# A change to a kernel

A Trainium2 kernel in raw Bass. Each change is traced through the code before it is run; then its result is given, and at the end why.

## The inputs

From the reference program:

~~~python
kernel_name = 'mk_seq_postln_d1_jaxref_r4_c45933'
_drawn_inputs = setup_inputs
def setup_inputs(seed: int=0):
    np.random.seed(seed)
    _w = jnp.asarray
    def _L0_attn_setup():
        import jax, jax.numpy as jnp
        import numpy as np
        K_FACTOR = 0.5
        key = jax.random.key(seed)
        k1, k2, k3, k4 = jax.random.split(key, 4)
        B, S, H, I = (1, 512, 1024, 2752)
        x = jax.random.normal(k1, (B, S, H), dtype=jnp.float32)
        w_gate = jax.random.normal(k2, (I, H), dtype=jnp.float32) * 0.02
        w_up = jax.random.normal(k3, (I, H), dtype=jnp.float32) * 0.02
        w_down = jax.random.normal(k4, (H, I), dtype=jnp.float32) * 0.02
        return {'x': x, 'w_gate': w_gate, 'w_up': w_up, 'w_down': w_down}
    _L0_attn_in = _L0_attn_setup()
    def _L0_ffn_setup():
        import jax, jax.numpy as jnp
        import numpy as np
        LORA_SCALING = 1.0 / 2.0
        def _qlora_linear(x, wq, A, B):
            w = jnp.tile(wq, (1, 4))
            base = x @ w.T
            lora = x @ A.T @ B.T
            return base + lora * LORA_SCALING
        key = jax.random.key(seed)
        ks = jax.random.split(key, 10)
        d, h, r = (1024, 2752, 2)
        return {'x': jax.random.normal(ks[0], (16, 1, d), dtype=jnp.float32), 'w1q': jax.random.normal(ks[1], (h, d // 4), dtype=jnp.float32) * 0.02, 'a1': jax.random.normal(ks[2], (r, d), dtype=jnp.float32) * 0.02, 'b1': jax.random.normal(ks[3], (h, r), dtype=jnp.float32) * 0.02, 'w3q': jax.random.normal(ks[4], (h, d // 4), dtype=jnp.float32) * 0.02, 'a3': jax.random.normal(ks[5], (r, d), dtype=jnp.float32) * 0.02, 'b3': jax.random.normal(ks[6], (h, r), dtype=jnp.float32) * 0.02, 'w2q': jax.random.normal(ks[7], (d, h // 4), dtype=jnp.float32) * 0.02, 'a2': jax.random.normal(ks[8], (r, h), dtype=jnp.float32) * 0.02, 'b2': jax.random.normal(ks[9], (d, r), dtype=jnp.float32) * 0.02}
    _L0_ffn_in = _L0_ffn_setup()
    _d = {'L0_attn_x': _L0_attn_in['x'], 'L0_attn_w_gate': _L0_attn_in['w_gate'], 'L0_attn_w_up': _L0_attn_in['w_up'], 'L0_attn_w_down': _L0_attn_in['w_down'], 'L0_ffn_w1q': _L0_ffn_in['w1q'], 'L0_ffn_a1': _L0_ffn_in['a1'], 'L0_ffn_b1': _L0_ffn_in['b1'], 'L0_ffn_w3q': _L0_ffn_in['w3q'], 'L0_ffn_a3': _L0_ffn_in['a3'], 'L0_ffn_b3': _L0_ffn_in['b3'], 'L0_ffn_w2q': _L0_ffn_in['w2q'], 'L0_ffn_a2': _L0_ffn_in['a2'], 'L0_ffn_b2': _L0_ffn_in['b2']}
    _x0 = _d['L0_attn_x']
    _d['L0_attn_x'] = jax.random.normal(jax.random.fold_in(jax.random.key(seed), 1), (2, 1024, 1024), dtype=_x0.dtype)
    del _x0
    return _d
def setup_inputs(seed=0):
    import zlib
    import numpy as np
    out = dict(_drawn_inputs(seed))
    spreads = {}
    factors = {'L0_ffn_a1': 8.0,
     'L0_ffn_b1': 8.0,
     'L0_ffn_a3': 8.0,
     'L0_ffn_b3': 8.0,
     'L0_ffn_a2': 8.0,
     'L0_ffn_b2': 8.0}
    for name, (base, spread) in spreads.items():
        noise = np.random.default_rng([zlib.crc32(name.encode()), seed]).standard_normal(out[name].shape)
        drawn = base * np.exp(spread * noise) if base else spread * noise
        out[name] = jnp.asarray(drawn.astype(out[name].dtype))
    for name, factor in factors.items():
        out[name] = (out[name] * factor).astype(out[name].dtype)
    return out
~~~

## The kernel

This version passes the check below. Parts that the changes do not touch are left out, as marked.

~~~python
from contextlib import ExitStack
import concourse.bass as bass
from concourse import mybir
F32 = mybir.dt.float32
F32R = mybir.dt.float32r
I8 = mybir.dt.int8
I16 = mybir.dt.int16
I32 = mybir.dt.int32
ALU = mybir.AluOpType
ACT = mybir.ActivationFunctionType
AX = mybir.AxisListType
RMAX = bass.bass_isa.ReduceOp.max
P = 128
TOK, H, I = 2048, 1024, 2752
TB = 512
NB = TOK // TB
NT = TB // P
KH = H // P
CW = 344
NJ = I // CW
KEEP_FROM = I // 2
NC = -(-I // P)
# ... lines 23 to 26 left out
EPS = 1e-5
NG, ND, NU = NJ * KH // 2, 2 * NC, NJ * KH // 2
USED0, USEDB = NG + NU, NG + ND + NU
Q4 = 4
HQ = H // Q4
KQ = HQ // P
IQ = I // Q4
CQ = -(-IQ // P)
LASTQ = IQ - (CQ - 1) * P
R = 2
LORA = 0.5
STEPS = CQ * Q4
LR = 96
NW2, NW13 = 2 * CQ, 4 * CQ
USED2 = USED0 + USEDB * (NB - 1) + ND
def rows_in(c):
    return P if c < NC - 1 else LASTC
def rows_of(c):
    return P if c < CQ - 1 else LASTQ
class Steps:
    def __init__(self, eng, sem):
        self.eng, self.sem, self.base, self.n, self.outer = eng, sem, 0, 0, []
# ... lines 49 to 52 left out
    def done(self):
        self.eng.wait_ge(self.sem, self.base + self.n)
# ... lines 55 to 57 left out
    def loop(self, i, per):
        self.outer.append((self.base, self.n))
        self.base, self.n = self.base + self.n + i * per, 0
    def end(self, per, count):
        assert self.n == per, (self.n, per)
        base, n = self.outer.pop()
        self.base, self.n = base, n + per * count
def program(nc, xT, xtok, wg, wu, wd, w13, w13t, w2, a13, a2, b1, b3, b2, out):
    x1 = nc.dram_tensor("x1", (NB, P, NT, H), F32, kind="Internal").ap()
    with ExitStack() as ctx:
# ... lines 68 to 74 left out
        at = {"next": start}
        def sb(name, shape, dt, size, offset=None):
            n = size
            for d in shape[1:]:
                n *= d
            o = at["next"] if offset is None else offset
            if offset is None:
                at["next"] = -(-(o + n) // 32) * 32
                assert at["next"] <= start + room, (name, at["next"] - start)
            at[name] = o
            return nc.alloc_sbuf_tensor_at(name, shape, dt, offset=o)
        v = sb("v", [P, NT, I], F32, 4)
        hTh = sb("hTh", [P, NC, TB], F32R, 4)
        hTl = sb("hTl", [P, NC, TB], F32R, 4)
        xTh = sb("xTh", [P, KH, TB], F32R, 4)
        xTl = sb("xTl", [P, KH, TB], F32R, 4)
        wh = sb("wh", [P, 8 * CW], F32R, 4)
        wl = sb("wl", [P, 8 * CW], F32R, 4)
        x_in_place = sb("x_in_place", [P, KH, TB], F32, 4, offset=at["xTl"])
        w_in_place = sb("w_in_place", [P, 8 * CW], F32, 4, offset=at["wl"])
# ... lines 95 to 121 left out
        mv = sb("mv", [P, NT, 2], F32, 4)
        ve = sb("ve", [P, NT], F32, 4)
        mhalf = sb("mhalf", [P, NT], F32, 4)
        rstd = sb("rstd", [P, NT], F32, 4)
        nbias = sb("nbias", [P, NT], F32, 4)
        over = {"at": at["v"]}
        def put(name, shape, dt):
            n = 4
            for d in shape[1:]:
                n *= d
            o = over["at"]
            over["at"] = -(-(o + n) // 32) * 32
            return sb(name, shape, dt, 4, offset=o)
        w2h = put("w2h", [P, CQ, H], F32R)
        b13 = put("b13", [P, I], F32R)
        b2s = put("b2s", [P, H], F32R)
        a2s = put("a2s", [P, Q4, CQ, 2 * R], F32R)
        a2raw = put("a2raw", [P, Q4, CQ, R], F32)
        a13s = put("a13s", [P, KH, 2 * R], F32)
        keep = put("keep", [P, 2], F32)
        t2s = put("t2s", [P, TB], F32R)
        assert over["at"] <= at["hTh"]
        over["at"] = at["xTh"]
        w2l = put("w2l", [P, CQ, H], F32R)
        w2_in_place = sb("w2_in_place", [P, CQ, H], F32, 4, offset=at["w2l"])
# ... lines 147 to 174 stand in the diff
        assert over["at"] <= at["junkd"]
        banks = [bank(f"bank{i}") for i in range(8)]
        raw_in = [sem(f"raw_in{i}") for i in range(4)]
        x_raw = [sem(f"x_raw{i}") for i in range(KH)]
        x_hi, x_lo = sem("x_hi"), sem("x_lo")
        w2_raw = [sem(f"w2_raw{i}") for i in range(NW2)]
        w2_hi, w2_lo = sem("w2_hi"), sem("w2_lo")
        hi_done, lo_done, pe_used = sem("hi_done"), sem("lo_done"), sem("pe_used")
        g_done, g_freed = sem("g_done"), sem("g_freed")
        u_done, u_freed = sem("u_done"), sem("u_freed")
        t_done, t_hi, t_lo = sem("t_done"), sem("t_hi"), sem("t_lo")
# ... lines 186 to 188 left out
        x_in, ve_ready, rstd_ready, nb_ready, norm_done, x1_out = (
            sem("x_in"), sem("ve_ready"), sem("rstd_ready"), sem("nb_ready"), sem("norm_done"), sem("x1_out"))
        xa_in = [sem(f"xa_in{i}") for i in range(2)]
        small_in, b_zero, b_in, b_ready, a_ready, keep_ready = (
            sem("small_in"), sem("b_zero"), sem("b_in"), sem("b_ready"), sem("a_ready"), sem("keep_ready"))
# ... lines 194 to 198 left out
        qh_done, ql_done, e_done, e_evac, y_in, out_done = (
            sem("qh_done"), sem("ql_done"), sem("e_done"), sem("e_evac"), sem("y_in"), sem("out_done"))
        passed_dve, passed_pool, passed_pe, passed_sp = (
            sem("passed_dve"), sem("passed_pool"), sem("passed_pe"), sem("passed_sp"))
# ... lines 203 to 208 stand in the diff
            return 4 * base + 16 * (i // 4) + 16
        def free_g(i, b, first):
            return (used_base(b, first) + i - 4 + 1) if (i >= 4 or not first) else None
        def free_d(i, base):
            return base + i - 4 + 1
        def free_u(i, base, first):
            if first or i >= 4:
# ... lines 216 to 218 left out
        def _(sp):
            def load(slot, dst, src, free):
                if free is not None:
                    sp.wait_ge(pe_used, free)
                sp.sem_inc(passed_sp, 1)
                sp.dma_start(dst, src).then_inc(raw_in[slot], 16)
# ... lines 225 to 228 left out
            def load_head(b, base, first):
                for i in range(4):
                    for k in (2 * i, 2 * i + 1):
                        if not first:
                            sp.wait_ge(pe_used, base - 4 + i + 1)
                        sp.sem_inc(passed_sp, 1)
# ... lines 235 to 237 left out
            def load_gu(w, base):
                with sp.Fori(0, NJ // 2 - 1) as jj:
                    for i in range(4, 12):
                        load_gu_piece(w, 2 * jj + i // 4, i, base + 8 * jj + i - 3)
                for i in range(NG - 4, NG):
                    load_gu_piece(w, NJ - 1, i, base + i - 3)
            def load_u(base, first):
# ... lines 245 to 258 stand in the diff
            def x_tiles(b1, used):
                sp.wait_ge(pe_used, used)
                sp.sem_inc(passed_sp, 1)
                sp.dma_start(y[:, :, :], xtok[bass.ds(b1, 1), :, :, :].rearrange("o p t h -> (o p) t h"))\
                    .then_inc(x_in, 16)
# ... lines 264 to 266 left out
            with sp.Fori(1, NB) as b:
# ... lines 268 to 270 left out
                load_d(base + NG)
                x_tiles(b - 1, base + NG + 16)
                load_u(base + NG + ND, False)
            def load_w2():
                for d in range(NW2):
# ... lines 276 to 299 stand in the diff
                    sp.dma_start(xa[:, t % 2, :], x1[bass.ds(b, 1), :, t, :].rearrange("o p h -> (o p) h"))\
                        .then_inc(xa_in[t % 2], 16)
            def load_13(b, chunks):
                base = USED2 + NW13 * b
                for c in chunks:
                    first = isinstance(b, int) and b == 0
                    for i in range(4):
# ... lines 307 to 318 stand in the diff
            def load_y(b):
                sp.wait_ge(x1_out, 16 * NT * NB)
                if isinstance(b, int) and b == 0:
                    pass
                else:
                    sp.wait_ge(out_done, 16 * NT * b)
# ... lines 325 to 333 stand in the diff
                load_xa(b)
                load_13(b, range(1, CQ))
                load_y(b)
            sp.wait_ge(out_done, 16 * NT * NB)
        @block.gpsimd
        def _(pool):
            nc.gpsimd.memset(ident[:], 0.0).then_inc(pool_s, 1)
            pool.wait_ge(pool_s, 1)
            nc.gpsimd.affine_select(out=ident[:], in_=ident[:], compare_op=ALU.not_equal, fill=1.0, base=0,
                                    pattern=[[-1, P]], channel_multiplier=1).then_inc(consts, 1)
            nc.gpsimd.iota(iota8[:], pattern=[[1, 8]], base=0, channel_multiplier=0,
                           allow_small_or_imprecise_dtypes=True).then_inc(consts, 1)
            nc.gpsimd.memset(mhalf[:], -0.5).then_inc(pool_s, 1)
            pool.wait_ge(pool_s, 2)
            def less(hi, lo, landed, done):
                nc.gpsimd.tensor_tensor(lo, landed, hi.bitcast(F32), ALU.subtract).then_inc(done, 1)
            def low(n, hi, lo, landed):
                pool.wait_ge(hi_done, n + 1)
                less(hi, lo, landed, lo_done)
# ... lines 353 to 367 left out
            def low_d(base):
                def one(n, d, rows):
                    s = slice((d % 4) * 512, (d % 4 + 1) * 512)
                    low(n, wh[0:rows, s], wl[0:rows, s], w_in_place[0:rows, s])
                for d in range(4):
                    one(base + d, d, rows_in(NC - 1 - d // 2))
                with pool.Fori(1, ND // 4) as g:
                    for d in range(4):
                        one(base + 4 * g + d, d, P)
            def flagged(b):
                pool.wait_ge(bad_ready, b + 1)
                pool.sem_inc(passed_pool, 1)
                nc.gpsimd.partition_all_reduce(flag[:, 0:1], bad[:, 0:1], P, RMAX).then_inc(flag_ready, 1)
            def inv_std(b1):
                pool.wait_ge(ve_ready, b1 + 1)
                nc.gpsimd.tensor_tensor(rstd[:], ve[:], mhalf[:], ALU.pow).then_inc(rstd_ready, 1)
# ... lines 384 to 391 left out
            with pool.Fori(1, NB) as b:
                base = used_base(b, False)
                low_head(b, base)
                low_gu(base, 4)
                low_d(base + NG)
                flagged(b)
                base_u = base + NG + ND
                for i in range(4):
# ... lines 400 to 421 stand in the diff
            def steps_2(b, last):
                def low_h(m):
                    rows = rows_of(m // Q4)
                    pool.wait_ge(hh_done, STEPS * b + m + 1)
                    nc.gpsimd.tensor_tensor(h2l[0:rows, m % 2, :], h2[0:rows, m % 2, :],
                                            h2h[0:rows, m % 2, :].bitcast(F32), ALU.subtract).then_inc(hl_done, 1)
                def low_q(c):
                    rows = rows_of(c)
                    pool.wait_ge(qh_done, CQ * b + c + 1)
                    nc.gpsimd.tensor_tensor(hql[0:rows, c, :], fold[0:rows, :], hqh[0:rows, c, :].bitcast(F32),
                                            ALU.subtract).then_inc(ql_done, 1)
                for m in range(STEPS):
                    c, q = m // Q4, m % Q4
                    if c < CQ - 1:
                        low_13(b, c + 1, q)
                    elif not last:
                        low_13(b + 1, 0, q)
                    if m:
# ... lines 440 to 452 stand in the diff
        def _(act):
            st = Steps(act, act_s)
            def high(count, slot, hi, piece):
                act.wait_ge(raw_in[slot], count)
                nc.scalar.copy(hi, piece).then_inc(hi_done, 1)
# ... lines 458 to 464 left out
            def head(b, base, i):
                for k in (2 * i, 2 * i + 1):
                    act.wait_ge(x_raw[k], 16 * b + 16)
                    nc.scalar.copy(xTh[:, k, :], x_in_place[:, k, :]).then_inc(x_hi, 1)
                high_gu_piece(landed(base, i), i)
            def evac(b, j, p, base):
                for t in range(NT):
                    if t < NT - 1:
                        act.wait_ge(g_done, 3 * NJ * b + 3 * j + t + 1)
                    else:
                        act.wait_ge(pe_used, base + 4 * j + 4)
# ... lines 476 to 494 left out
            def search(b, piece):
                for r in range(ROUNDS):
                    act.wait_ge(probe, ROUNDS * b + r + 1)
                    for t in (2, 3):
                        for h in range(2):
                            st.done()
                            ins = nc.scalar.activation(junka[:, :], v[:, t, h * (I // 2):(h + 1) * (I // 2)], ACT.Sign,
                                                       bias=negt[:, t:t + 1], accum_out=ssum[:, t - 2, h:h + 1])
# ... lines 503 to 506 left out
                    act.sem_inc(signs, 1)
                    piece()
            def turned(b, j, p):
                for m, c in enumerate(SETS[j]):
                    act.wait_ge(t_done, NC * b + c + 1)
                    if c == YC and not (isinstance(b, int) and b == 0):
                        act.wait_ge(x1_out, 16 * NT * b)
                    rows = rows_in(c)
                    nc.scalar.copy(hTh[0:rows, c, :], banks[4 * p + m][0:rows, :]).then_inc(t_hi, 1)
            def up(b, base, given, behind, other=None):
                for i in range(given, 4):
                    high_gu_piece(landed(base, i), i)
                for j in range(NJ):
                    for i in range(4):
# ... lines 521 to 525 left out
                        elif n >= given:
                            high_gu_piece(landed(base, n), n)
                    if j == 2 and other is not None:
                        other()
# ... lines 530 to 541 stand in the diff
            for i in range(4):
                high_gu_piece(landed(NG, i), i)
            evac(0, NJ - 1, 1, 0)
# ... lines 545 to 558 left out
            with act.Fori(1, NB - 1) as b:
                st.loop(b - 1, 4 * ROUNDS)
                block_1(b, lambda i: head(b + 1, used_base(b + 1, False), i))
                st.end(4 * ROUNDS, NB - 2)
            last_d = used_base(NB, False)
            block_1(NB - 1, lambda i: high_d(last_d, i) if i < 3 else None)
# ... lines 565 to 576 stand in the diff
            def turned_x(b, t):
                act.wait_ge(x1t_done, NT * b + t + 1)
                if not (isinstance(b, int) and b == 0 and t == 0):
                    act.wait_ge(t1_done, NT * b + t)
                    act.wait_ge(l_fold, NT * b + t)
# ... lines 582 to 588 stand in the diff
                    if m >= 2:
                        act.wait_ge(t2_done, STEPS * b + m - 1)
                    nc.scalar.copy(h2h[0:rows, m % 2, :], h2[0:rows, m % 2, :]).then_inc(hh_done, 1)
                def high_q(c):
                    rows = rows_of(c)
                    act.wait_ge(f_done, CQ * b + c + 1)
                    nc.scalar.copy(hqh[0:rows, c, :], fold[0:rows, :]).then_inc(qh_done, 1)
                for m in range(STEPS):
                    c, q = m // Q4, m % Q4
                    if c < CQ - 1:
                        high_13(b, c + 1, q)
                    elif not last:
                        high_13(b + 1, 0, q)
                    rows = rows_of(c)
                    act.wait_ge(gg_done, STEPS * b + m + 1)
                    if m >= 2:
                        act.wait_ge(h_done, STEPS * b + m - 1)
                    nc.scalar.activation(sg[0:rows, m % 2, :], banks[2 * (m % 2)][0:rows, :], ACT.Silu).then_inc(s_done, 1)
                    if m:
# ... lines 608 to 628 stand in the diff
            st = Steps(dve, dve_s)
            es = Steps(dve, exact_s)
            EXACT = 2 + 31 * (5 + NT) + NT + 1 + NT * (1 + 7 * NJ)
            V = nc.vector
            dve.sem_inc(g_freed, 8)
            dve.sem_inc(u_freed, 8)
# ... lines 635 to 650 left out
            def say_probe():
                st.done()
                V.tensor_scalar(negt[:], tc[:, 0, :], -1.0, None, ALU.mult).then_inc(probe, 1)
# ... lines 654 to 772 left out
            def take_down(b1, used):
                dve.wait_ge(x_in, 16 * (b1 + 1))
                for n in range(2):
                    for t in range(NT):
                        if t < NT - 1:
                            dve.wait_ge(d_done, 6 * b1 + 3 * n + t + 1)
                        else:
                            dve.wait_ge(pe_used, used + ND - 1 + n)
# ... lines 781 to 795 stand in the diff
                                       op1=ALU.mult).then_inc(nb_ready, 1)
            def masked(b, j):
                for t in range(NT):
                    s, g = v[:, t, j * CW:(j + 1) * CW], sgn[:, t, j * CW:(j + 1) * CW]
                    st.done()
                    step(V.scalar_tensor_tensor(out=s, in0=s, scalar=tc[:, 0, t:t + 1], in1=s, op0=ALU.is_ge,
# ... lines 802 to 804 left out
            def take_up(b, used, bias=None):
                masked(b, 0)
                for j in range(NJ):
                    for t in range(NT):
# ... lines 809 to 812 left out
                        else:
                            dve.wait_ge(pe_used, used + 4 * j + 4)
                        V.tensor_tensor(s, banks[4 * (j % 2) + t][:, 0:CW], s, ALU.mult).then_inc(u_freed, 1)
# ... lines 816 to 819 left out
                    for m, c in enumerate(SETS[j]):
                        rows = rows_in(c)
                        dve.wait_ge(t_hi, NC * b + c + 1)
                        V.tensor_tensor(hTl[0:rows, c, :], banks[4 * (j % 2) + m][0:rows, :],
                                        hTh[0:rows, c, :].bitcast(F32), ALU.subtract).then_inc(t_lo, 1)
# ... lines 825 to 827 left out
            n0 = st.n
# ... lines 829 to 831 left out
            per = st.n - n0 + 3 * NT
            with dve.Fori(1, NB) as b:
                st.loop(b - 1, per)
                es.loop(b - 1, EXACT)
                one(b)
# ... lines 837 to 846 stand in the diff
                step(V.tensor_copy(a2s[p_, :, c_, 0:R], a2raw[p_, :, c_, :]))
            st.done()
            for p_, c_ in A2:
# ... lines 850 to 855 stand in the diff
                    dve.wait_ge(uu_done, STEPS * b)
                st.done()
                V.tensor_reduce(xf[:], x1T[:, :, :].rearrange("p (q h) t -> p h t q", q=Q4), AX.X, ALU.add)\
                    .then_inc(l_fold, 1)
                dve.wait_ge(l_fold, NT * b + t + 1)
                tt = slice(t * P, (t + 1) * P)
# ... lines 862 to 864 left out
            def low_rank_x(b):
# ... lines 866 to 876 left out
                dve.sem_inc(l_ready, 1)
            def steps_2(b):
                for m in range(STEPS):
                    c, q = m // Q4, m % Q4
                    rows = rows_of(c)
                    dve.wait_ge(uu_done, STEPS * b + m + 1)
                    dve.wait_ge(s_done, STEPS * b + m + 1)
                    if m >= 2:
                        dve.wait_ge(hl_done, STEPS * b + m - 1)
                    st.done()
                    V.tensor_tensor(h2[0:rows, m % 2, :], banks[2 * (m % 2) + 1][0:rows, :], sg[0:rows, m % 2, :],
                                    ALU.mult).then_inc(h_done, 1)
                    dve.wait_ge(h_done, STEPS * b + m + 1)
                    if q == 1:
                        if c:
                            dve.wait_ge(ql_done, CQ * b + c)
                        step(V.tensor_tensor(fold[0:rows, :], h2[0:rows, 0, :], h2[0:rows, 1, :], ALU.add))
                    elif q > 1:
                        st.done()
                        ins = V.tensor_tensor(fold[0:rows, :], fold[0:rows, :], h2[0:rows, m % 2, :], ALU.add)
                        if q == 3:
                            ins.then_inc(f_done, 1)
# ... lines 899 to 904 stand in the diff
                step(V.tensor_copy(t2s[0:n, :], banks[4][0:n, :]))
                step(V.tensor_copy(t2s[64:64 + n, :], banks[4][0:n, :]))
                st.done()
                V.tensor_tensor(t2s[32:32 + n, :], banks[4][0:n, :], t2s[0:n, :].bitcast(F32), ALU.subtract)\
                    .then_inc(t2_ready, 1)
            def take_out(b, t):
                if t == 0:
                    dve.wait_ge(y_in, 16 * (b + 1))
                for n in range(2):
                    dve.wait_ge(e_done, 2 * NT * b + 2 * t + n + 1)
                    s = y[:, t, n * 512:(n + 1) * 512]
                    V.tensor_tensor(s, banks[2 * (t % 2) + n][:, :], s, ALU.add).then_inc(e_evac, 1)
            dve.wait_ge(keep_ready, 5)
# ... lines 918 to 932 stand in the diff
                    fold_x(b + 1, t)
# ... lines 934 to 942 stand in the diff
                take_out(NB - 1, t)
            dve.wait_ge(e_evac, 2 * NT * NB)
            norm_sums(2 * NB - 1)
            norm_bias(2 * NB - 1)
        @block.tensor
        def _(pe):
# ... lines 949 to 953 left out
            def chunk(b, base, jj, q, done, first_waits, inside=None, takes_x=False):
                for i in range(4):
# ... lines 956 to 968 left out
                    ins.then_inc(pe_used, 1)
                    if i == 2 and inside is not None:
                        inside()
            def turn(b, j, p):
                pe.wait_ge(u_freed, 8 + 4 * NJ * b + 4 * (j + 1))
                pe.sem_inc(passed_pe, 1)
                for m, c in enumerate(SETS[j]):
# ... lines 976 to 979 left out
                    ins.then_inc(t_done, 1)
            def turned(b, j):
                pe.wait_ge(t_lo, NC * b + SETS[j][-1] + 1)
                pe.sem_inc(passed_pe, 1)
# ... lines 984 to 1053 left out
            def steps_2(b):
                base = USED2 + NW13 * b
                pe.wait_ge(l_ready, b + 1)
                def low_h(m, frees):
# ... lines 1058 to 1063 left out
                    if frees:
                        i1.then_inc(pe_used, 4)
                    nc.tensor.matmul(banks[4][0:2 * R, :], w, h2l[0:rows, m % 2, :], start=False,
                                     stop=m == STEPS - 1).then_inc(t2_done, 1)
                for m in range(STEPS):
                    c, q = m // Q4, m % Q4
                    rows = rows_of(c)
                    if q == 0:
                        pe.wait_ge(lo_done, base + 4 * c + 4)
                        pe.sem_inc(passed_pe, 1)
                    for i, (low_x, done) in enumerate(((lg, gg_done), (lu, uu_done))):
                        dst = banks[2 * (m % 2) + i][0:rows, :]
                        if m >= 2:
                            pe.wait_ge((s_done, h_done)[i], STEPS * b + m - 1)
                            pe.sem_inc(passed_pe, 1)
# ... lines 1079 to 1082 left out
                        nc.tensor.matmul(dst, b13[0:LR, mm], low_x[0:LR, :], start=False, stop=True).then_inc(done, 1)
# ... lines 1084 to 1087 left out
            def down_2(b, t):
                if t == 0:
                    pe.wait_ge(ql_done, CQ * (b + 1))
                    pe.sem_inc(passed_pe, 1)
                elif t >= 2:
                    pe.wait_ge(e_evac, 2 * NT * b + 2 * (t - 1))
                    pe.sem_inc(passed_pe, 1)
                tt = slice(t * P, (t + 1) * P)
                for n in range(2):
                    dst, w = banks[2 * (t % 2) + n][:, :], slice(n * 512, (n + 1) * 512)
# ... lines 1098 to 1101 left out
                    if t == 0 and n == 0:
                        pe.wait_ge(t2_ready, b + 1)
                        pe.sem_inc(passed_pe, 1)
                    nc.tensor.matmul(dst, t2s[0:LR, tt], b2s[0:LR, w], start=False, stop=True).then_inc(e_done, 1)
            pe.wait_ge(small_in, 16 * 9)
            pe.wait_ge(d_evac, 8 * NB)
            for t in range(NT):
                turn_x(0, t)
                low_rank(0, t)
            pe.wait_ge(b_ready, 4)
# ... lines 1112 to 1123 stand in the diff
def kernel(L0_attn_x, L0_attn_w_gate, L0_attn_w_up, L0_attn_w_down, L0_ffn_w1q, L0_ffn_a1, L0_ffn_b1, L0_ffn_w3q,
           L0_ffn_a3, L0_ffn_b3, L0_ffn_w2q, L0_ffn_a2, L0_ffn_b2):
    import numpy as np
    import concourse.bacc as bacc
    from concourse.bass_utils import run_bass_kernel_spmd as run
    x = np.asarray(L0_attn_x).reshape(TOK, H)
# ... lines 1130 to 1138 left out
    a13 = np.concatenate([np.asarray(L0_ffn_a1), np.asarray(L0_ffn_a3)]).reshape(2 * R, KH, P)
# ... lines 1140 to 1151 left out
~~~

## The check

Each version is built for the chip and then run in the instruction-level simulator with its race detector on. The run must end, and the outputs must be finite and agree with the reference within bounds. A version can fail by a data race, a semaphore race, a deadlock, NaN or inf, wrong values, a read of memory that it has not written, or a refusal by the build. The simulator fills memory that was never written with NaN and refuses most reads of bytes that still belong to an earlier tile.

## Change 1, to the kernel above

~~~diff
--- before.py
+++ after.py
@@ -147,28 +147,30 @@
         xa = put("xa", [P, 2, H], F32)
         assert over["at"] <= at["wh"]
         over["at"] = at["hTh"]
-        w13h = put("w13h", [P, 8, 512], F32R)
         x1T = put("x1T", [P, KH, P], F32)
         xf = put("xf", [P, KQ, P], F32)
+        th = put("th", [P, TB], F32R)
+        tl = put("tl", [P, TB], F32R)
+        w13h = put("w13h", [P, 8, 512], F32R)
         lg = put("lg", [P, TB], F32R)
-        lu = put("lu", [P, TB], F32R)
-        th = put("th", [P, TB], F32R)
         assert over["at"] <= at["y"]
         over["at"] = at["hTl"]
-        w13l = put("w13l", [P, 8, 512], F32R)
-        w13_in_place = sb("w13_in_place", [P, 8, 512], F32, 4, offset=at["w13l"])
         xsh = put("xsh", [P, KQ, TB], F32R)
         xsl = put("xsl", [P, KQ, TB], F32R)
-        tl = put("tl", [P, TB], F32R)
-        over_bt = over["at"]
         sg = put("sg", [P, 2, TB], F32)
         h2 = put("h2", [P, 2, TB], F32)
         h2h = put("h2h", [P, 2, TB], F32R)
         h2l = put("h2l", [P, 2, TB], F32R)
         fold = put("fold", [P, TB], F32)
+        lu = put("lu", [P, TB], F32R)
+        w13l = put("w13l", [P, 8, 512], F32R)
         assert over["at"] <= at["xTh"]
-        over["at"] = over_bt
+        w13_in_place = sb("w13_in_place", [P, 8, 512], F32, 4, offset=at["w13l"])
+        over["at"] = at["w13l"]
         braw = put("braw", [P, I + H], F32)
+        assert over["at"] <= at["xTh"]
+        def down_done_with(name, h):
+            return USED2 - ND + 2 * (NC - (at[name] - at[h]) // (TB * 4))
         over["at"] = at["wh"]
         hqh = put("hqh", [P, CQ, TB], F32R)
         hql = put("hql", [P, CQ, TB], F32R)
@@ -203,6 +205,7 @@
         exact_s = sem("exact_s")
         consts, dve_s, act_s, pool_s = sem("consts"), sem("dve_s"), sem("act_s"), sem("pool_s")
         block = ctx.enter_context(nc.Block())
+        LAST_D = USED2 - ND
         def used_base(b, first):
             return 0 if first else USED0 + USEDB * (b - 1)
         def landed(base, i):
@@ -245,14 +248,18 @@
                 for i in range(4):
                     load_gu_piece(wu, 0, i, free_u(i, base, first))
                 load_gu(wu, base)
-            def load_d(base, between=None):
+            def load_d(base, meanwhile=None):
                 def piece(c, d, free, rows=P):
                     s = slice(d % 4 * 512, (d % 4 + 1) * 512)
                     load(d % 4, w_in_place[0:rows, s], wd[bass.ds(c * P, rows), d % 2 * 512:(d % 2 + 1) * 512], free)
                 for d in range(4):
                     piece(NC - 1 - d // 2, d, free_d(d, base), rows_in(NC - 1 - d // 2))
-                if between is not None:
-                    between()
+                if meanwhile is not None:
+                    for d in range(4, ND):
+                        if d in meanwhile:
+                            meanwhile[d]()
+                        piece(NC - 1 - d // 2, d, base + d - 3)
+                    return
                 with sp.Fori(1, ND // 4) as g:
                     for d in range(4):
                         piece(NC - 1 - d // 2 - 2 * g, d, base + 4 * g + d - 3)
@@ -276,24 +283,24 @@
                     rows = rows_of(d // 2)
                     sp.dma_start(w2_in_place[0:rows, d // 2, (d % 2) * 512:(d % 2 + 1) * 512],
                                  w2[d // 2 * P:d // 2 * P + rows, (d % 2) * 512:(d % 2 + 1) * 512]).then_inc(w2_raw[d], 16)
-            load_d(used_base(NB, False), load_w2)
-            x_tiles(NB - 1, used_base(NB, False) + 16)
-            sp.wait_ge(t_done, NC * NB)
-            sp.dma_start(a13s[:, :, :], a13).then_inc(small_in, 16)
-            for q in range(Q4):
-                for c0, n in ((0, CQ - 1), (CQ - 1, 1)):
-                    rows = rows_of(c0)
-                    sp.dma_start(a2raw[0:rows, q, c0:c0 + n, :],
-                                 a2[q * IQ + c0 * P:q * IQ + c0 * P + n * rows, :].rearrange("(c p) r -> p c r", p=rows))\
-                        .then_inc(small_in, 16)
-            sp.wait_ge(b_zero, 1)
-            for g in range(3):
-                for i, (src, c0) in enumerate(((b1, 0), (b3, 0), (b2, I), (b2, I))):
-                    r0 = 32 * g + R * (i % 2)
-                    sp.dma_start(braw[r0:r0 + R, c0:c0 + src.shape[1]], src).then_inc(b_in, 16)
-            def load_xa(b):
+            def load_small():
+                sp.wait_ge(t_done, NC * NB)
+                sp.dma_start(a13s[:, :, :], a13).then_inc(small_in, 16)
+                for q in range(Q4):
+                    for c0, n in ((0, CQ - 1), (CQ - 1, 1)):
+                        rows = rows_of(c0)
+                        sp.dma_start(a2raw[0:rows, q, c0:c0 + n, :],
+                                     a2[q * IQ + c0 * P:q * IQ + c0 * P + n * rows, :]
+                                     .rearrange("(c p) r -> p c r", p=rows)).then_inc(small_in, 16)
+            def load_b():
+                sp.wait_ge(b_zero, 1)
+                for g in range(3):
+                    for i, (src, c0) in enumerate(((b1, 0), (b3, 0), (b2, I), (b2, I))):
+                        r0 = 32 * g + R * (i % 2)
+                        sp.dma_start(braw[r0:r0 + R, c0:c0 + src.shape[1]], src).then_inc(b_in, 16)
+            def load_xa(b, tiles=range(NT)):
                 sp.wait_ge(x1_out, 16 * NT * (b + 1))
-                for t in range(NT):
+                for t in tiles:
                     if t >= 2 or not (isinstance(b, int) and b == 0):
                         sp.wait_ge(x1t_done, NT * b + t - 1)
                     sp.sem_inc(passed_sp, 1)
@@ -307,12 +314,13 @@
                         w, k = i // 2, i % 2
                         s, m = (c % 2) * 4 + i, Q4 * rows_of(c)
                         if first and c < 2:
-                            sp.wait_ge(pe_used, USED2)
+                            if c == i == 0:
+                                sp.wait_ge(b_ready, 4)
+                                sp.wait_ge(pe_used, down_done_with("w13h", "hTh"))
                         else:
                             sp.wait_ge(pe_used, base + 4 * (c - 1))
-                        if not (first and c == 0):
-                            sp.sem_inc(passed_sp, 1)
-                            sp.wait_ge(hi_done, base + 4 * (c - 1) + i + 1)
+                        sp.sem_inc(passed_sp, 1)
+                        sp.wait_ge(hi_done, base + 4 * (c - 1) + i + 1)
                         sp.sem_inc(passed_sp, 1)
                         sp.dma_start(w13_in_place[:, s, 0:m], w13[c, w, k] if c < CQ - 1 else w13t[w, k])\
                             .then_inc(raw_in[i], 16)
@@ -325,9 +333,11 @@
                 sp.sem_inc(passed_sp, 1)
                 sp.dma_start(y[:, :, :], x1[bass.ds(b, 1), :, :, :].rearrange("o p t h -> (o p) t h"))\
                     .then_inc(y_in, 16)
-            load_13(0, (0,))
-            load_xa(0)
-            load_13(0, range(1, CQ))
+            load_d(LAST_D, {4: load_w2, 5: load_small, 6: lambda: load_xa(0, (0, 1)), 22: load_b,
+                            24: lambda: x_tiles(NB - 1, LAST_D + 16)})
+            load_13(0, (0, 1))
+            load_xa(0, (2, 3))
+            load_13(0, range(2, CQ))
             load_y(0)
             with sp.Fori(1, NB) as b:
                 load_13(b, (0,))
@@ -400,22 +410,31 @@
                     low_gu_piece(base_u + i, i)
                 inv_std(b - 1)
                 low_gu(base_u, 4)
-            low_d(used_base(NB, False))
-            for d in range(NW2):
-                c, s, rows = d // 2, slice((d % 2) * 512, (d % 2 + 1) * 512), rows_of(d // 2)
-                pool.wait_ge(w2_hi, d + 1)
-                less(w2h[0:rows, c, s], w2l[0:rows, c, s], w2_in_place[0:rows, c, s], w2_lo)
-            inv_std(NB - 1)
-            nc.gpsimd.memset(keep[:], 1.0).then_inc(pool_s, 1)
-            pool.wait_ge(pool_s, 3)
-            nc.gpsimd.affine_select(out=keep[:, 0:1], in_=keep[:, 0:1], compare_op=ALU.is_ge, fill=0.0, base=R - 1,
-                                    pattern=[[0, 1]], channel_multiplier=-1).then_inc(keep_ready, 1)
-            nc.gpsimd.affine_select(out=keep[:, 1:2], in_=keep[:, 1:2], compare_op=ALU.is_ge, fill=0.0, base=-R,
-                                    pattern=[[0, 1]], channel_multiplier=1).then_inc(keep_ready, 1)
-            pool.wait_ge(pe_used, USED2)
-            nc.gpsimd.memset(braw[0:LR, :], 0.0).then_inc(b_zero, 1)
-            for i, z in enumerate((lg, lu, t2s)):
-                nc.gpsimd.memset(z[0:LR, :].bitcast(F32), 0.0).then_inc(keep_ready, 1)
+            for d in range(ND):
+                sl = slice((d % 4) * 512, (d % 4 + 1) * 512)
+                rows = rows_in(NC - 1 - d // 2)
+                low(LAST_D + d, wh[0:rows, sl], wl[0:rows, sl], w_in_place[0:rows, sl])
+                if d == 4:
+                    pool.wait_ge(t_done, NC * NB)
+                    nc.gpsimd.memset(keep[:], 1.0).then_inc(pool_s, 1)
+                    pool.wait_ge(pool_s, 3)
+                    nc.gpsimd.affine_select(out=keep[:, 0:1], in_=keep[:, 0:1], compare_op=ALU.is_ge, fill=0.0,
+                                            base=R - 1, pattern=[[0, 1]], channel_multiplier=-1).then_inc(keep_ready, 1)
+                    nc.gpsimd.affine_select(out=keep[:, 1:2], in_=keep[:, 1:2], compare_op=ALU.is_ge, fill=0.0,
+                                            base=-R, pattern=[[0, 1]], channel_multiplier=1).then_inc(keep_ready, 1)
+                    nc.gpsimd.memset(t2s[0:LR, :].bitcast(F32), 0.0).then_inc(keep_ready, 1)
+                if d == 19:
+                    pool.wait_ge(pe_used, down_done_with("braw", "hTl"))
+                    nc.gpsimd.memset(braw[0:LR, :], 0.0).then_inc(b_zero, 1)
+                if d == 28:
+                    pool.wait_ge(pe_used, max(down_done_with("lg", "hTh"), down_done_with("lu", "hTl")))
+                    nc.gpsimd.memset(lg[0:LR, :].bitcast(F32), 0.0).then_inc(keep_ready, 1)
+                    nc.gpsimd.memset(lu[0:LR, :].bitcast(F32), 0.0).then_inc(keep_ready, 1)
+                if d >= ND - NW2:
+                    e = d - (ND - NW2)
+                    c, sl, rows = e // 2, slice((e % 2) * 512, (e % 2 + 1) * 512), rows_of(e // 2)
+                    pool.wait_ge(w2_hi, e + 1)
+                    less(w2h[0:rows, c, sl], w2l[0:rows, c, sl], w2_in_place[0:rows, c, sl], w2_lo)
             def low_13(b, c, i):
                 s, m = (c % 2) * 4 + i, Q4 * rows_of(c)
                 low(USED2 + NW13 * b + 4 * c + i, w13h[:, s, 0:m], w13l[:, s, 0:m], w13_in_place[:, s, 0:m])
@@ -440,13 +459,15 @@
                         low_h(m - 1)
                     if q == 0 and c:
                         low_q(c - 1)
+                    if m == 5:
+                        inv_std(NB + b - 1)
                 low_h(STEPS - 1)
                 low_q(CQ - 1)
             for i in range(4):
                 low_13(0, 0, i)
-            with pool.Fori(0, NB - 1) as b:
+            steps_2(0, False)
+            with pool.Fori(1, NB - 1) as b:
                 steps_2(b, False)
-                inv_std(NB + b)
             steps_2(NB - 1, True)
             inv_std(2 * NB - 1)
         @block.scalar
@@ -530,12 +551,16 @@
             def norm(b1, n, dst, sent):
                 act.wait_ge(nb_ready, n + 1)
                 for t in range(NT):
-                    nc.scalar.activation(y[:, t, :], y[:, t, :], ACT.Identity, scale=rstd[:, t:t + 1],
-                                         bias=nbias[:, t:t + 1]).then_inc(norm_done, 1)
+                    norm_tile(t)
                 for t in range(NT):
-                    act.wait_ge(norm_done, NT * n + t + 1)
-                    act.dma_start(dst[bass.ds(b1, 1), :, t, :].rearrange("o p h -> (o p) h"), y[:, t, :])\
-                        .then_inc(sent, 16)
+                    send_tile(n, t, b1, dst, sent)
+            def norm_tile(t):
+                nc.scalar.activation(y[:, t, :], y[:, t, :], ACT.Identity, scale=rstd[:, t:t + 1],
+                                     bias=nbias[:, t:t + 1]).then_inc(norm_done, 1)
+            def send_tile(n, t, b1, dst, sent):
+                act.wait_ge(norm_done, NT * n + t + 1)
+                act.dma_start(dst[bass.ds(b1, 1), :, t, :].rearrange("o p h -> (o p) h"), y[:, t, :])\
+                    .then_inc(sent, 16)
             for i in range(4):
                 head(0, 0, i)
             gate(0, 0, True)
@@ -565,12 +590,17 @@
             turned(NB - 1, NJ - 1, 1)
             for d in range(3, ND):
                 high_d(last_d, d)
-            act.wait_ge(t_done, NC * NB)
-            for d in range(NW2):
-                c, s, rows = d // 2, slice((d % 2) * 512, (d % 2 + 1) * 512), rows_of(d // 2)
-                act.wait_ge(w2_raw[d], 16)
-                nc.scalar.copy(w2h[0:rows, c, s], w2_in_place[0:rows, c, s]).then_inc(w2_hi, 1)
-            norm(NB - 1, NB - 1, x1, x1_out)
+                if d == 29:
+                    act.wait_ge(b_in, 16 * 12)
+                    nc.scalar.mul(b13[0:LR, :], braw[0:LR, 0:I], LORA).then_inc(b_ready, 1)
+                    nc.scalar.mul(b2s[0:LR, :], braw[0:LR, I:I + H], LORA).then_inc(b_ready, 1)
+                if d >= ND - NW2 - 2 and d < ND - 2:
+                    e = d - (ND - NW2 - 2)
+                    if e == 0:
+                        act.wait_ge(t_done, NC * NB)
+                    c, sl, rows = e // 2, slice((e % 2) * 512, (e % 2 + 1) * 512), rows_of(e // 2)
+                    act.wait_ge(w2_raw[e], 16)
+                    nc.scalar.copy(w2h[0:rows, c, sl], w2_in_place[0:rows, c, sl]).then_inc(w2_hi, 1)
             def high_13(b, c, i):
                 s, m = (c % 2) * 4 + i, Q4 * rows_of(c)
                 high(4 * (USED2 + NW13 * b) + 16 * (c + 1), i, w13h[:, s, 0:m], w13_in_place[:, s, 0:m])
@@ -582,7 +612,7 @@
                 for i in range(2):
                     nc.scalar.copy(x1T[:, 4 * i:4 * i + 4, :].rearrange("p k t -> p (k t)"), banks[5 + i][:, :])\
                         .then_inc(x1t_ready, 1)
-            def steps_2(b, last):
+            def steps_2(b, last, before):
                 def high_h(m):
                     rows = rows_of(m // Q4)
                     act.wait_ge(h_done, STEPS * b + m + 1)
@@ -608,21 +638,27 @@
                         high_h(m - 1)
                     if q == 0 and c:
                         high_q(c - 1)
+                    t = (m - 8) // 2
+                    if m == 8:
+                        act.wait_ge(nb_ready, NB + b)
+                    if 0 <= t < NT and m % 2 == 0:
+                        norm_tile(t)
+                    elif 0 <= t < NT:
+                        send_tile(NB + b - 1, t, *before)
                 high_h(STEPS - 1)
                 high_q(CQ - 1)
             for i in range(4):
                 high_13(0, 0, i)
             for t in range(NT):
                 turned_x(0, t)
-            act.wait_ge(b_in, 16 * 12)
-            nc.scalar.mul(b13[0:LR, :], braw[0:LR, 0:I], LORA).then_inc(b_ready, 1)
-            nc.scalar.mul(b2s[0:LR, :], braw[0:LR, I:I + H], LORA).then_inc(b_ready, 1)
-            with act.Fori(0, NB - 1) as b:
-                steps_2(b, False)
+            steps_2(0, False, (NB - 1, x1, x1_out))
+            for t in range(NT):
+                turned_x(1, t)
+            with act.Fori(1, NB - 1) as b:
+                steps_2(b, False, (b - 1, out, out_done))
                 for t in range(NT):
                     turned_x(b + 1, t)
-                norm(b, NB + b, out, out_done)
-            steps_2(NB - 1, True)
+            steps_2(NB - 1, True, (NB - 2, out, out_done))
             norm(NB - 1, 2 * NB - 1, out, out_done)
         @block.vector
         def _(dve):
@@ -781,15 +817,15 @@
                         s = y[:, t, n * 512:(n + 1) * 512]
                         V.tensor_tensor(s, banks[2 * t + n][:, :], s, ALU.add).then_inc(d_evac, 1)
                 dve.wait_ge(d_evac, 8 * (b1 + 1))
-                norm_sums(b1)
-            def norm_sums(n):
-                for t in range(NT):
+            def norm_sums(n, tiles=range(NT)):
+                for t in tiles:
                     for i in range(2):
                         step(V.bn_stats(stats[:, t, i, :], y[:, t, i * 512:(i + 1) * 512]))
                     st.done_apart(passed_dve)
                     step(V.bn_aggr(mv[:, t, :], stats[:, t, :, :].rearrange("p n s -> p (n s)")))
-                st.done()
-                V.tensor_scalar(ve[:], mv[:, :, 1], EPS, None, ALU.add).then_inc(ve_ready, 1)
+                if tiles[-1] == NT - 1:
+                    st.done()
+                    V.tensor_scalar(ve[:], mv[:, :, 1], EPS, None, ALU.add).then_inc(ve_ready, 1)
             def norm_bias(n):
                 dve.wait_ge(rstd_ready, n + 1)
                 V.scalar_tensor_tensor(out=nbias[:], in0=mv[:, :, 0], scalar=-1.0, in1=rstd[:], op0=ALU.mult,
@@ -837,10 +873,9 @@
                 es.end(EXACT, NB - 1)
                 used = used_base(b, False)
                 take_down(b - 1, used + NG)
+                norm_sums(b - 1)
                 take_up(b, used + NG + ND, b - 1)
                 st.end(per, NB - 1)
-            take_down(NB - 1, used_base(NB, False))
-            norm_bias(NB - 1)
             dve.wait_ge(small_in, 16 * 9)
             A2 = [(slice(0, P), slice(0, CQ - 1)), (slice(0, LASTQ), slice(CQ - 1, CQ))]
             for p_, c_ in A2:
@@ -850,6 +885,12 @@
                 for q in range(Q4):
                     V.tensor_tensor(a2s[p_, q, c_, R:2 * R], a2raw[p_, q, c_, :], a2s[p_, q, c_, 0:R].bitcast(F32),
                                     ALU.subtract).then_inc(a_ready, 1)
+            dve.wait_ge(b_ready, 2)
+            V.scalar_tensor_tensor(out=b13[64:LR, :], in0=braw[64:LR, 0:I], scalar=LORA,
+                                   in1=b13[64:LR, :].bitcast(F32), op0=ALU.mult, op1=ALU.subtract).then_inc(b_ready, 1)
+            V.scalar_tensor_tensor(out=b2s[64:LR, :], in0=braw[64:LR, I:I + H], scalar=LORA,
+                                   in1=b2s[64:LR, :].bitcast(F32), op0=ALU.mult, op1=ALU.subtract).then_inc(b_ready, 1)
+            take_down(NB - 1, LAST_D)
             def fold_x(b, t):
                 dve.wait_ge(x1t_ready, 2 * (NT * b + t + 1))
                 if t == 0 and not (isinstance(b, int) and b == 0):
@@ -899,6 +940,10 @@
                             dve.wait_ge(f_done, CQ * b + c + 1)
                         else:
                             step(ins)
+                    if 1 <= m <= NT:
+                        norm_sums(NB + b - 1, [m - 1])
+                    if m == 7:
+                        norm_bias(NB + b - 1)
             def low_rank_h(b):
                 n = 2 * R
                 dve.wait_ge(t2_done, STEPS * (b + 1))
@@ -918,15 +963,7 @@
             for t in range(NT):
                 fold_x(0, t)
             low_rank_x(0)
-            dve.wait_ge(b_ready, 2)
-            V.scalar_tensor_tensor(out=b13[64:LR, :], in0=braw[64:LR, 0:I], scalar=LORA,
-                                   in1=b13[64:LR, :].bitcast(F32), op0=ALU.mult, op1=ALU.subtract).then_inc(b_ready, 1)
-            V.scalar_tensor_tensor(out=b2s[64:LR, :], in0=braw[64:LR, I:I + H], scalar=LORA,
-                                   in1=b2s[64:LR, :].bitcast(F32), op0=ALU.mult, op1=ALU.subtract).then_inc(b_ready, 1)
-            n0 = st.n
-            SB = 2 * 6 + 2 + 8 + 2 * NT + 3 * NT
-            with dve.Fori(0, NB - 1) as b:
-                st.loop(b, SB)
+            def block_2(b):
                 steps_2(b)
                 low_rank_h(b)
                 for t in range(NT):
@@ -934,9 +971,13 @@
                     take_out(b, t)
                 dve.wait_ge(e_evac, 2 * NT * (b + 1))
                 low_rank_x(b + 1)
-                norm_sums(NB + b)
-                norm_bias(NB + b)
-                st.end(SB, NB - 1)
+            n0 = st.n
+            block_2(0)
+            per = st.n - n0
+            with dve.Fori(1, NB - 1) as b:
+                st.loop(b - 1, per)
+                block_2(b)
+                st.end(per, NB - 2)
             steps_2(NB - 1)
             low_rank_h(NB - 1)
             for t in range(NT):
@@ -1112,12 +1153,15 @@
             pe.wait_ge(a_ready, 2 * Q4)
             pe.wait_ge(keep_ready, 5)
             pe.wait_ge(w2_lo, NW2)
-            with pe.Fori(0, NB - 1) as b:
+            def block_2(b):
                 steps_2(b)
                 for t in range(NT):
                     turn_x(b + 1, t)
                     down_2(b, t)
                     low_rank(b + 1, t)
+            block_2(0)
+            with pe.Fori(1, NB - 1) as b:
+                block_2(b)
             steps_2(NB - 1)
             for t in range(NT):
                 down_2(NB - 1, t)
~~~

### Trace

1. Diff hunks in order.
   - Layout: `th`, `tl`, `w13h`, `lg` move inside hTh. `lu`, `w13l`, `braw` move inside hTl. `down_done_with` is new.
   - `LAST_D` = USED2 - ND.
   - SP: `load_d` is unrolled with `meanwhile`. `load_small`, `load_b` and split `load_xa`/`load_13` are new, with new waits on b_ready, pe_used and hi_done.
   - Pool: the last down is unrolled with keep, t2s, braw, lg, lu and w2 work inside. `inv_std` moves to m == 5.
   - ACT: b13/b2s and w2h copies move into the last down. `norm_tile`/`send_tile` spread over m = 8..15.
   - DVE: `norm_sums`/`norm_bias` spread over m = 1..7, and b13/b2s residuals come before `take_down`. Block 0 is peeled on all engines.

2. Constants: NB=4, NT=4, NC=22, NG=NU=32, ND=44, CQ=6, LASTQ=48, STEPS=24, NW2=12, NW13=24. USED2 = 64 + 108*3 + 44 = 432. LAST_D = 388 = used_base(4, False).

3. Bytes in hTh (45056, 2048 per chunk): x1T 0-4096, xf to 5120, th to 7168, tl to 9216, w13h to 25600, lg to 27648. The printed assert bounds this by `at["y"]`; y is 16384 bytes, and its address line is left out.
   In hTl: xsh and xsl to 8192, sg 12288, h2 16384, h2h 20480, h2l 24576, fold 26624, lu 28672, w13l 45056. This is exactly the buffer's size, so `<= at["xTh"]` holds. braw is 15104 bytes, 28672-43776, inside.

4. Are the release counts right? Pieces run `NC - 1 - d // 2`, so chunk c is finished after 2*(22-c) pieces.
   - w13h starts in chunk 4: 388+36 = 424.
   - lg starts in chunk 12: 408. lu is in chunk 13: 406. braw starts in chunk 14: 404.
   - Descending order makes the lowest touched chunk the last one read, and floor division picks that chunk. lg spans 12 and 13, covered by 408, and the Pool takes the max, 408.
   - x1T, xf, th, tl and the low part of hTl are first written after the whole down: PE has `pe.wait_ge(d_evac, 8 * NB)` before `turn_x`.

5. braw, w13l and w13_in_place share bytes. Can a w13 load overwrite braw early? SP waits `b_ready, 4` at c == i == 0. Two of those increments are ACT's multiplies and two are DVE's residuals, every reader of braw. Later loads follow on SP. ACT writes w13h only after raw_in, so it inherits SP's 424. For c = 1 the same wait covers slots 4..7.

6. Could two DMAs on one raw_in slot be confused? The Trainium skill's DMA page warns that two in flight on one semaphore can fill each other's count. For c=0 SP waits hi_done >= 432-4+i+1 = 429+i, the ACT copy of d = 40+i. For c=1 it waits 433+i, the copy of w13 chunk 0. Each slot is consumed before its next DMA; closed.

7. Work pulled into the down, traced for a cycle.
   - SP before piece 4: w2 loads, at the same position as before; piece 3 waited pe_used 388, so up has finished with xTh/xTl.
   - Before piece 5: `t_done, NC * NB` = 88, before a13s and a2raw land over v.
   - Before 6: xa tiles 0 and 1 need x1_out 64, from block 0, long sent. xa occupies 24576-32768 past xTh, disjoint from w2l.
   - Before 22: b_zero. Pool gives it after low 19 and pe_used 404, i.e. 16 pieces, all of whose low halves exist.
   - Before 24: `x_tiles` with pe_used 404, the same threshold as before.
   - ACT at d = 29 waits b_in 192 = 12 DMAs, issued before piece 22. DVE waits b_ready 2 before `take_down`; nothing in the down needs DVE. No cycle.

8. ACT writes b13 over v at d = 29, while the `t_done` wait inside this loop comes at d = 30. Is v still read by transposes? b_in follows `load_b`, which follows `load_small`'s t_done wait on SP, and b_zero follows Pool's t_done wait at d == 4. The order comes with b_in, so this is closed. a2s is ordered through small_in; keep and t2s through Pool's own wait.

9. w2: ACT handles e = d-30, d = 30..41, all 12. Pool handles e = d-32, d = 32..43, all 12, waiting w2_hi e+1, given after high_d(30+e). Pool trails, so no deadlock. keep_ready: two selects, t2s, lg, lu = 5, matching `wait_ge(keep_ready, 5)` on DVE and PE.

10. SP after the down: beyond `b_ready` 4, `pe_used` 424 and ACT's copies of down pieces 40 to 43, load_13(0,(0,1)) needs only high_13(0,0,i), which ACT does before `turned_x`. Then xa 2 needs x1t_done 1, obtainable from tile 0. ACT's turned_x(0,2) comes later. Closed.

11. Norm chain at b = 0: DVE sums tiles at m = 1..4 for n = 3, and ve_ready becomes 4. Pool at m = 5 runs `inv_std(NB + b - 1)` = 3, wants 4. DVE at m = 7 `norm_bias(3)`; ACT at m = 8 wants nb_ready 4.
   DVE at m = 7 needs hl_done 6 (Pool m = 6) and s_done 8 (ACT m = 7); neither waits for nb_ready. At b = 2, n = 5. Last b = 3: n = 6, then n = 7 at the tail. Each index is used once.

12. Is y replaced too early? `load_y(0)` waits x1_out 256, sent by ACT m = 9..15. SP is not needed by ACT until high_13(1,0,q) at m = 20, so no cycle. For b >= 1 it waits out_done 64*b, the sends made in steps_2(b). DVE's bn_stats reads of y precede nb_ready, hence the sends. `take_out` waits y_in. Sums of block b-1 come after `e_evac, 2*NT*(b+1)` in the preceding block_2.
   Does nbias/rstd reuse race the previous norm? Those reads precede norm_done, the send, x1_out (for `load_y(0)`) or out_done, load_y and y_in, which DVE waits on before the next sums. For n = 3, ACT's x1_out wait in `turned` stands between them and t_hi.

13. DVE step counts: first loop `per` still has 3*NT = 12 for norm_sums, now called right after `take_down` in that loop. Phase 2: per is measured on block_2(0): 12 + 12 from norm_sums + low-rank parts, the old SB of 42 by its terms. The loop runs b = 1, 2; `st.end(per, NB - 2)` is 2. fold_x and low_rank_x bodies are partly left out, but the one printed special case adds a wait, not a step. `ve` is written only when `tiles[-1] == 3`, after st.done().

14. send_tile: b = 0 gives NT*3+t+1 and block 3 of x1; loop b writes `out` at b-1; the last gives NB-2, then norm(NB-1, 7). Four output blocks, 256 in out_done, as SP finally expects. PE and ACT peeling covers turn_x for 1, 2, 3 once each.

15. Weighing: no fault found in printed lines. The riskiest access is the w13 load and ACT's w13h write into hT chunks while the down still runs; `sp.wait_ge(b_ready, 4)` with `pe_used` 424 closes it. Remaining risk lies in left-out bodies. The version is expected to pass.

Verdict before the run: it passes the check (chance of passing: 84 in 100).

### Result

The version passed the check.

## Why change 1 passed

A near version failed with a semaphore race:

~~~text
SemaphoreRace: SP (I-945) increments semaphore 100:raw_in0 from 1728 to 1744 and is not ordered after Activation (I-3972)'s wait for it >= 1728, which can be met by SP (I-932) (incremented it to 1728) and also by this update: on hardware the wait may pass after either.
~~~

From that version to this one:

~~~diff
--- before.py
+++ after.py
@@ -320,7 +320,6 @@
                         else:
                             sp.wait_ge(pe_used, base + 4 * (c - 1))
-                        if not (first and c == 0):
-                            sp.sem_inc(passed_sp, 1)
-                            sp.wait_ge(hi_done, base + 4 * (c - 1) + i + 1)
+                        sp.sem_inc(passed_sp, 1)
+                        sp.wait_ge(hi_done, base + 4 * (c - 1) + i + 1)
                         sp.sem_inc(passed_sp, 1)
                         sp.dma_start(w13_in_place[:, s, 0:m], w13[c, w, k] if c < CQ - 1 else w13t[w, k])\
~~~

The easiest place to break was the reuse of `raw_in` when the w13 loads move up behind the last down loads. Before the change, `sp.wait_ge(pe_used, USED2)` (432, the whole down) ordered chunk 0's loads. Now `down_done_with("w13h", "hTh")` gives 388 + 2*(22-4) = 424, which covers 36 of the 44 down pieces and says nothing about ACT's copies of pieces 40 to 43.

In the near version chunk 0 skipped the `hi_done` wait. Its message fits exactly. Down piece 40 brings `raw_in0` to 4*388 + 16*10 + 16 = 1728, and w13 chunk 0 brings it to 4*432 + 16 = 1744. ACT's wait for 1728 could therefore be met by either update. `b_ready` 4 does not help, since ACT gives its share after piece 29.

This version makes the wait unconditional: `hi_done` >= 432 - 4 + i + 1 = 429 + i, which is ACT's copy of piece 40 + i and comes after its `raw_in` wait. The rule is in the message, and the Trainium skill's DMA page says likewise that two DMAs in flight on one semaphore can fill each other's count. The bytes are protected separately, by 424 and by `sp.wait_ge(b_ready, 4)` for `braw`.

On a chip. No chip run of this version is shown, and a pass in the simulator leaves that open.

The trace in hindsight. Step 6 decided it: it asked the near version's question and closed it with `hi_done` 429 + i for chunk 0 and 433 + i for chunk 1, both correct on recount. Step 15 names the w13 load and ACT's w13h write into hTl and hTh bytes during the down as the riskiest access and cites `b_ready` and 424; those guard the memory, while the near run failed on the semaphore that step 6 had closed. The address of `y` in step 3 and the bodies of `fold_x` and `low_rank_x` in step 13 rest partly on left-out lines; the pass settles both for the simulator.

To carry over. When a load is moved ahead of a full-completion wait and reuses a counting DMA semaphore, check separately that the consumer of the previous load on that slot has passed its wait, or that the new load is ordered after the increments which that wait counts; a weaker threshold that frees the bytes may not order the semaphore.
